# A change to a kernel

A Trainium2 kernel in Tile for eight cores. Each change is traced through the code before it is run; then its result is given, and at the end why.

## The inputs

From the reference program:

~~~python
kernel_name = 'mk_decoder_preln_d1_seqx_r8_4354c8'
~~~

The reference program's inputs, by name, type and shape, before any split over the cores:

~~~text
x: bfloat16 [4, 256, 256]
ctx_1024: bfloat16 [4, 256, 128]
L0_attn_w_atten: bfloat16 [768, 256]
L0_attn_w_proj: bfloat16 [256, 256]
L0_xattn_Wq: bfloat16 [128, 128]
L0_xattn_bq: bfloat16 [128]
L0_xattn_Wk: bfloat16 [128, 128]
L0_xattn_bk: bfloat16 [128]
L0_ffn_W_up: bfloat16 [1024, 256]
L0_ffn_W_gate: bfloat16 [1024, 256]
L0_ffn_W_down: bfloat16 [256, 1024]
~~~

## The kernel

This version passes the check below.

~~~python
import numpy as np
import ml_dtypes
import concourse.bass as bass
from concourse import mybir
from concourse.replica_groups import get_cc_xor_peer_info
BF = mybir.dt.bfloat16
F32 = mybir.dt.float32
I16 = mybir.dt.int16
A = mybir.AluOpType
ACT = mybir.ActivationFunctionType
X = mybir.AxisListType.X
ET = mybir.EngineType
NEG = -1.0e30
def input_shard_spec():
    b = ("core_a", "core_b")
    c = b + ("hbm",)
    return {
        "x": (b, None, None),
        "ctx_1024": (b, None, None),
        "L0_ffn_W_up": (c, None),
        "L0_ffn_W_gate": (c, None),
        "L0_ffn_W_down": (None, c),
    }
def _consts():
    p = np.arange(128)
    theta = 10000.0 ** (-(2.0 * (p % 8)) / 16.0)
    ang = theta[:, None] * np.arange(256)[None, :]
    rope = np.concatenate([np.cos(ang), np.sin(ang)], axis=1)
    mb = np.where(np.arange(129)[None, :] > 2 * (p % 64)[:, None] + 1, NEG, 0.0)
    pm = ((p // 8) % 4)[:, None] == np.arange(4)[None, :]
    b = ml_dtypes.bfloat16
    return mb.astype(b), rope.astype(b), pm.astype(np.float32)
def kernel(tc, ins, outs):
    nc = tc.nc
    out = outs[0]
    mb_np, rope_np, pm_np = _consts()
    mb_d = nc.inline_tensor(mb_np, name="k_mask")
    rope_d = nc.inline_tensor(rope_np, name="k_rope")
    pm_d = nc.inline_tensor(pm_np, name="k_parity")
    with (
        tc.sbuf_pool(name="sb", bufs=1) as sb,
        tc.psum_pool(name="psW", bufs=1) as psW,
        tc.psum_pool(name="psA", bufs=3) as psA,
        tc.psum_pool(name="psS", bufs=4) as psS,
        tc.manual_schedule(engines={ET.PE, ET.Activation, ET.DVE, ET.Pool, ET.SP}),
    ):
        def bank(name, shape, dt=F32):
            return psA.tile(shape, dt, name=name, tag="m")
        def sbank(name, shape, dt=F32):
            return psS.tile(shape, dt, name=name, tag="s")
        T = lambda name, shape, dt=BF: sb.tile(shape, dt, name=name)
        mm = nc.tensor.matmul
        trn = nc.tensor.transpose
        ts, tt, stt = nc.vector.tensor_scalar, nc.vector.tensor_tensor, nc.vector.scalar_tensor_tensor
        act = nc.scalar.activation
        vcopy, scopy, pcopy = nc.vector.tensor_copy, nc.scalar.copy, nc.gpsimd.tensor_copy
        x_sb = T("x_sb", [128, 2, 256])
        ctx = T("ctx", [128, 2, 128])
        wq = T("wq", [128, 128])
        wk = T("wk", [128, 128])
        wT = T("wT", [128, 2, 768])
        wpT = T("wpT", [128, 2, 256])
        rope_t = T("rope_t", [128, 512])
        bq = T("bq", [128, 1])
        pm = T("pm", [128, 4], F32)
        mb = T("mb", [128, 129])
        wp = T("wp", [128, 2, 256])
        ws = T("ws", [128, 3, 256])
        wsT = [T(f"wsT{m}", [128, 2, 128] if m < 2 else [128, 256]) for m in range(3)]
        ffn = [ins["L0_ffn_W_up"], ins["L0_ffn_W_gate"], ins["L0_ffn_W_down"]]
        nc.sync.dma_start(out=x_sb[:, 0, :], in_=ins["x"][0, 0:128, :])
        nc.scalar.dma_start(out=x_sb[:, 1, :], in_=ins["x"][0, 128:256, :])
        nc.scalar.preload_act_table_set("natural_log_exp_and_others")
        nc.scalar.dma_start(out=ctx[:], in_=ins["ctx_1024"][0].rearrange("(a p) d -> p a d", p=128))
        for m in range(2):
            nc.scalar.dma_start(out=ws[:, m, :], in_=ffn[m][:, :])
        nc.sync.dma_start_transpose(out=wT[:], in_=ins["L0_attn_w_atten"][:, :])
        for m in range(3):
            nc.sync.dma_start_transpose(out=wsT[m][:], in_=ffn[m][:, :])
        wsrc = T("wsrc", [128, 512])
        eps = T("eps", [128, 1], F32)
        nc.vector.memset(wsrc[:], 0.0)
        nc.vector.memset(eps[:], 1e-5)
        onec = T("onec", [128, 1])
        ones = T("ones", [128, 128], F32)
        part = T("part", [128, 4], F32)
        nc.vector.memset(part[:], 0.0)
        nc.vector.memset(onec[:], 1.0)
        nc.vector.memset(ones[:], 1.0)
        every = T("every", [128, 8, 256])
        nc.vector.memset(every[:, 1:8, :], 0.0)
        ident = T("ident", [128, 128])
        nc.gpsimd.memset(ident[:], 0.0)
        nc.gpsimd.affine_select(out=ident[:], in_=ident[:], compare_op=A.not_equal, fill=1.0, base=0, pattern=[[-1, 128]], channel_multiplier=1)
        nc.gpsimd.dma_start(out=ws[:, 2, :].rearrange("p (a e) -> p a e", a=2), in_=ffn[2].rearrange("(a p) e -> p a e", p=128))
        nc.gpsimd.dma_start(out=rope_t[:], in_=rope_d[:, :])
        nc.gpsimd.dma_start(out=wq[:], in_=ins["L0_xattn_Wq"][:, :])
        nc.gpsimd.dma_start(out=wk[:], in_=ins["L0_xattn_Wk"][:, :])
        nc.gpsimd.dma_start(out=bq[:], in_=ins["L0_xattn_bq"].rearrange("(p o) -> p o", o=1))
        nc.gpsimd.dma_start(out=pm[:], in_=pm_d[:, :])
        nc.gpsimd.dma_start(out=mb[:], in_=mb_d[:, :])
        nc.gpsimd.dma_start(out=wp[:], in_=ins["L0_attn_w_proj"].rearrange("(a p) d -> p a d", p=128))
        h_po = nc.gpsimd.snap(nc.gpsimd.partition_id() % 2)
        cosk, sink = rope_t[:, 0:256], rope_t[:, 256:512]
        vx = T("vx", [128, 2, 16, 17])
        XA = T("XA", [128, 2, 256])
        XI = T("XI", [128, 2, 256])
        RM = T("RM", [128, 2, 256])
        msk = T("msk", [128, 128])
        sel = T("sel", [128, 64])
        ropq = T("ropq", [128, 2, 128])
        pcopy(sel[:], ident[:, bass.ds(h_po, 64, 2)])
        for i in range(2):
            pcopy(ropq[:, i, :], rope_t[:, i * 256 : i * 256 + 256][:, bass.ds(h_po, 128, 2)])
        pcopy(msk[:], mb[:, bass.ds(1 - h_po, 128)])
        nc.gpsimd.memset(vx[:, :, :, 16:17], 1.0)
        nc.gpsimd.memset(XI[:], 0.0)
        for i in range(2):
            pcopy(XI[:, i, 128 * i : 128 * i + 128], ident[:])
        wb = [psW.tile([128, 512], F32, name="wb", tag="w")]
        def warm(n, w=512):
            for _ in range(n):
                mm(wb[0][:, 0:w], lhsT=wsrc[:, 0:128], rhs=wsrc[:, 0:w], start=True, stop=True)
        warm(3)
        h_pe = nc.tensor.snap(nc.tensor.partition_id() % 2)
        warm(5)
        st1 = T("st1", [128, 2, 6], F32)
        mv1 = T("mv1", [128, 2, 2], F32)
        rs1 = [T(f"rs1{i}", [128, 1], F32) for i in range(2)]
        xn = [T(f"xn{i}", [128, 256]) for i in range(2)]
        ctxT = T("ctxT", [128, 256], F32)
        g32 = T("g32", [128, 129], F32)
        t32 = T("t32", [128, 256], F32)
        xT = T("xT", [128, 2, 2, 128])
        for i in range(2):
            nc.vector.bn_stats(st1[:, i, :], x_sb[:, i, :])
            nc.vector.bn_aggr(mv1[:, i, :], st1[:, i, :])
            act(rs1[i][:], mv1[:, i, 1:2], ACT.Ln, bias=eps[:, 0:1])
            act(rs1[i][:], rs1[i][:], ACT.Exp, scale=-0.5)
        for i in range(2):
            ts(xn[i][:], x_sb[:, i, :], mv1[:, i, 0:1], rs1[i][:], op0=A.subtract, op1=A.mult)
        aw = T("aw", [128, 768])
        p_x = [bank(f"p_x{t}", [128, 2, 128], BF) for t in range(2)]
        p_ct = bank("p_ct", [128, 256], BF)
        def xtrans(t):
            for d in range(2):
                trn(p_x[t][:, d, :], xn[t][:, d * 128 : d * 128 + 128], ident[:])
        xtrans(0)
        scopy(xT[:, 0], p_x[0][:])
        xtrans(1)
        vcopy(xT[:, 1], p_x[1][:])
        for i in range(2):
            trn(p_ct[:, i * 128 : i * 128 + 128], ctx[:, i, :], ident[:])
        scopy(ctxT[:], p_ct[:])
        ts(aw[:].bitcast(I16), ws[:].rearrange("p a b -> p (a b)").bitcast(I16), 0x7FFF, None, op0=A.bitwise_and)
        qp = bank("p_q", [128, 2, 128])
        for e in range(2):
            for d in range(2):
                mm(qp[:, e, :].rearrange("p (t q) -> p t q", t=2), lhsT=wT[:, d, e:256:2], rhs=xT[:, :, d, bass.ds(h_pe, 64, 2)], start=(d == 0), stop=(d == 1))
        kp = bank("p_k", [128, 2, 256])
        for e in range(2):
            for d in range(2):
                mm(kp[:, e, :].rearrange("p (t q) -> p t q", t=2), lhsT=wT[:, d, 256 + e : 512 : 2], rhs=xT[:, :, d, :], start=(d == 0), stop=(d == 1))
        qs = T("qs", [128, 2, 128])
        ks = T("ks", [128, 2, 256])
        scopy(qs[:], qp[:])
        for e in range(2):
            scopy(ks[:, e, :], kp[:, e, :])
        asum = T("asum", [128, 3], F32)
        sums = T("sums", [128, 8, 4], F32)
        p_ab = sbank("p_ab", [128, 4])
        for m in range(3):
            for b in range(2):
                mm(p_ab[:, m : m + 1], lhsT=aw[:, m * 256 + b * 128 : m * 256 + b * 128 + 128], rhs=onec[:], start=(m == 0 and b == 0), stop=(m == 2 and b == 1), skip_group_check=True)
        vcopy(asum[:], p_ab[:, 0:3])
        vp = bank("p_v", [128, 2, 256])
        for t in range(2):
            for d in range(2):
                mm(vp[:, t, :], lhsT=xT[:, t, d, :], rhs=wT[:, d, 512:768], start=(d == 0), stop=(d == 1))
        p_tot = sbank("p_tot", [128, 4])
        mm(p_tot[:, 0:3], lhsT=ones[:], rhs=asum[:], start=True, stop=True)
        p_g = sbank("p_g", [128, 129])
        mm(p_g[:, 0:128], lhsT=wq[:], rhs=wk[:], start=True, stop=False, skip_group_check=True)
        mm(p_g[:, 128:129], lhsT=wk[:], rhs=bq[:], start=False, stop=True, skip_group_check=True)
        scopy(g32[:], p_g[:])
        qT = T("qT", [128, 2, 128])
        kT = T("kT", [128, 2, 256])
        qm = [T(f"qm{pr}", [128, 2, 2, 128]) for pr in range(2)]
        def rope(dst, src, c, s, n, nm):
            a, b = T("ra" + nm, [128, 2, n]), T("rb" + nm, [128, 2, n])
            tt(a[:], src[:], c.unsqueeze(1).to_broadcast([128, 2, n]), op=A.mult)
            tt(b[:], src[:], s.unsqueeze(1).to_broadcast([128, 2, n]), op=A.mult)
            if nm == "q":
                vcopy(part[:, 0:3], p_tot[:, 0:3])
            tt(dst[:, 0, :], a[:, 0, :], b[:, 1, :], op=A.subtract)
            tt(dst[:, 1, :], a[:, 1, :], b[:, 0, :], op=A.add)
        rope(qT, qs, ropq[:, 0, :], ropq[:, 1, :], 128, "q")
        with tc.collective(replica_groups=[list(range(8))], shared_outs=[sums[:]], sems=1) as cc:
            (recv,) = cc.sems
            cc.remote_dma_broadcast_einops(sums[:], part[:], remote_sem=recv, repeat="R p f -> S p R f")
            cc.wait_inc(recv, 16, acquire=[sums[:]])
        for a in range(2):
            act(qm[0][:, :, a, :], qT[:], ACT.Copy, scale=pm[:, a : a + 1])
        scopy(vx[:, :, :, 0:16], vp[:].rearrange("p t (h d) -> p t h d", d=16))
        p_wp = sbank("p_wp", [128, 2, 256], BF)
        for c in range(2):
            for n in range(2):
                trn(p_wp[:, c, n * 128 : n * 128 + 128], wp[:, n, c * 128 : c * 128 + 128], ident[:])
        scopy(wpT[:], p_wp[:])
        warm(1)
        p_t = bank("p_t", [128, 256])
        mm(p_t[:], lhsT=g32[:, 0:128], rhs=ctxT[:], start=True, stop=True)
        rope(kT, ks, cosk, sink, 256, "k")
        for a in range(2):
            ts(qm[1][:, :, a, :], qT[:], pm[:, 2 + a : 3 + a], None, op0=A.mult)
        ts(t32[:], p_t[:], g32[:, 128:129], None, op0=A.add)
        idr = ident[:, 0:64].unsqueeze(1).to_broadcast([128, 2, 64])
        a2 = lambda ap: ap.rearrange("p (a q) -> p a q", a=2)
        def s_mask(s):
            mm(a2(s[:, 0:256])[:, :, 0:64], lhsT=msk[:], rhs=idr, start=True, stop=False, skip_group_check=True)
            mm(a2(s[:, 256:384]), lhsT=msk[:], rhs=idr, start=False, stop=False, skip_group_check=True)
        def s_qk(pr, js, ss):
            for e in range(2):
                for j, s in zip(js, ss):
                    r = slice(32 * j, 32 * j + 32)
                    mm(a2(s[:, 0:256]), lhsT=kT[r, e, 0:128], rhs=qm[pr][r, e, :, :], start=False, stop=False, skip_group_check=True)
            for e in range(2):
                for j, s in zip(js, ss):
                    r = slice(32 * j, 32 * j + 32)
                    mm(a2(s[:, 256:384]), lhsT=kT[r, e, 128:256], rhs=qm[pr][r, e, :, 64:128], start=False, stop=(e == 1), skip_group_check=True)
        PT = [[T(f"PT{pr}{j}", [128, 384]) for j in range(4)] for pr in range(2)]
        def s_exp(pr, j, s):
            act(PT[pr][j][:], s[:], ACT.Exp, scale=0.25)
        S0 = [sbank("s", [128, 384]) for _ in range(4)]
        for s in S0:
            s_mask(s)
        warm(1)
        s_qk(0, range(4), S0)
        for j in range(4):
            s_exp(0, j, S0[j])
        en = bank("p_en", [128, 2, 256])
        for i in range(2):
            mm(en[:, i, :], lhsT=t32[:, i * 128 : i * 128 + 128], rhs=ctxT[:], start=True, stop=True)
        nmx = T("nmx", [128, 2], F32)
        ea = T("ea", [128, 2, 256])
        es = T("es", [128, 2], F32)
        er = T("er", [128, 2], F32)
        tot = T("tot", [128, 3], F32)
        scl = T("scl", [128, 3], F32)
        inv = T("inv", [128, 3], F32)
        sgd = T("sgd", [128, 1], F32)
        ti = T("ti", [128, 3, 256], I16)
        tw = [T("twug", [128, 512]), T("twd", [128, 256])]
        tug = T("tug", [128, 8, 2, 2, 128])
        td = T("td", [128, 8, 256])
        nc.vector.tensor_reduce(tot[:], sums[:, :, 0:3].rearrange("p r m -> p m r"), axis=X, op=A.add)
        ts(scl[:], tot[:], 1.0 / 262144.0, 1e-8, op0=A.mult, op1=A.add)
        nc.vector.reciprocal(inv[:], scl[:])
        def tern(m):
            src = wsT[m][:].rearrange("p c e -> p (c e)") if m < 2 else wsT[m][:]
            ts(ti[:, m, :], src, inv[:, m : m + 1], -1.0, op0=A.mult, op1=A.max)
        tern(0)
        tern(1)
        ts(tw[0][:], ti[:, 0:2, :].rearrange("p m f -> p (m f)"), 1.0, None, op0=A.min)
        nc.vector.tensor_reduce(nmx[:], en[:], axis=X, op=A.max, negate=True)
        tern(2)
        ts(tw[1][:], ti[:, 2, :], 1.0, None, op0=A.min)
        with tc.collective(replica_groups=[list(range(8))], shared_outs=[tug[:], td[:]], sems=2) as cc:
            cc.remote_dma_broadcast_einops(tug[:].rearrange("p r m c e -> p r (m c e)"), tw[0][:], remote_sem=cc.sems[0], repeat="R p f -> S p R f")
            cc.remote_dma_broadcast_einops(td[:], tw[1][:], remote_sem=cc.sems[1], repeat="R p f -> S p R f")
            cc.wait_inc(cc.sems[0], 16, acquire=[tug[:]])
            cc.wait_inc(cc.sems[1], 16, acquire=[td[:]])
        def s1(g):
            ss = [sbank("s", [128, 384]) for _ in range(2)]
            for s in ss:
                s_mask(s)
            s_qk(1, (2 * g, 2 * g + 1), ss)
            return ss
        yp = None
        def av(pr, j):
            for a in range(2):
                h = 4 * j + 2 * pr + a
                mm(yp[:, h, :], lhsT=PT[pr][j][:, a * 128 : a * 128 + 128], rhs=vx[:, 0, h, :], start=(pr == 0 and j == 0 and a == 0), stop=False, skip_group_check=True)
            for a in range(2):
                h = 4 * j + 2 * pr + a
                mm(yp[64:128, h, :], lhsT=PT[pr][j][:, 256 + a * 64 : 320 + a * 64], rhs=vx[:, 1, h, :], start=False, stop=(pr == 1 and j == 3 and a == 1), skip_group_check=True)
        wb[0] = psW.tile([128, 512], F32, name="wb3", tag="w")
        ss0 = s1(0)
        warm(1)
        for j in range(2):
            s_exp(1, j, ss0[j])
        p_xo = bank("p_xo", [128, 2, 128])
        for n in range(2):
            for t in range(2):
                mm(p_xo[:, n, t * 64 : t * 64 + 64], lhsT=x_sb[:, t, n * 128 : n * 128 + 128], rhs=sel[:], start=(n == 0 and t == 0), stop=(n == 1 and t == 1), skip_group_check=True)
        xoT = T("xoT", [128, 2, 128])
        vcopy(xoT[:], p_xo[:])
        yp = psW.tile([128, 16, 17], F32, name="p_y", tag="w")
        av(0, 0)
        av(0, 1)
        ss1 = s1(1)
        for i in range(2):
            act(ea[:, i, :], en[:, i, :], ACT.Exp, bias=nmx[:, i : i + 1], accum_out=es[:, i : i + 1])
        for j in range(2):
            s_exp(1, 2 + j, ss1[j])
        av(0, 2)
        av(0, 3)
        wb[0] = bank("wb2", [128, 512])
        warm(2)
        nc.vector.reciprocal(er[:], es[:])
        dg = T("dg", [128, 2, 128])
        for i in range(2):
            ts(dg[:, i, :], ident[:], er[:, i : i + 1], None, op0=A.mult)
        pat = bank("p_at", [128, 2, 256])
        for n in range(2):
            for m in range(2):
                mm(pat[:, n, m * 128 : m * 128 + 128], lhsT=ea[:, m, n * 128 : n * 128 + 128], rhs=dg[:, m, :], start=(n == 0 and m == 0), stop=(n == 1 and m == 1), skip_group_check=True)
        vcopy(XA[:], pat[:])
        accX = sbank("accX", [128, 256])
        accA = sbank("accA", [128, 256])
        av(1, 0)
        for n in range(2):
            mm(accX[:], lhsT=xoT[:, n, :], rhs=XI[:, n, :], start=(n == 0), stop=False, skip_group_check=True)
        av(1, 1)
        av(1, 2)
        p_m = bank("p_m", [128, 2, 256])
        for c in range(2):
            for n in range(2):
                mm(p_m[:, c, :], lhsT=wp[:, n, c * 128 : c * 128 + 128], rhs=XA[:, n, :], start=(n == 0), stop=(n == 1))
        scopy(RM[:], p_m[:])
        av(1, 3)
        yn = T("yn", [128, 256])
        yT = T("yT", [128, 2, 128])
        rl = T("rl", [128, 16], F32)
        def ynorm(c):
            hs = slice(c * 8, c * 8 + 8)
            nc.vector.reciprocal(rl[:, hs], yp[:, hs, 16])
            tt(yn[:, c * 128 : c * 128 + 128].rearrange("p (h d) -> p h d", d=16), yp[:, hs, 0:16], rl[:, hs].unsqueeze(2).to_broadcast([128, 8, 16]), op=A.mult)
        def ytrans(c):
            p = bank("p_yT", [128, 128], BF)
            trn(p[:], yn[:, c * 128 : c * 128 + 128], ident[:])
            vcopy(yT[:, c, :], p[:])
        def yproj(c):
            mm(accX[:], lhsT=yT[:, c, :], rhs=wpT[:, c, :], start=False, stop=(c == 1), skip_group_check=True)
        def yprojA(c):
            mm(accA[:], lhsT=yT[:, c, :], rhs=RM[:, c, :], start=False, stop=(c == 1), skip_group_check=True)
        ynorm(0)
        ytrans(0)
        for n in range(2):
            mm(accA[:], lhsT=xoT[:, n, :], rhs=XA[:, n, :], start=(n == 0), stop=False, skip_group_check=True)
        ynorm(1)
        yproj(0)
        ytrans(1)
        yprojA(0)
        yprojA(1)
        yproj(1)
        warm(1)
        def bn(src, nm):
            st = T("st" + nm, [128, 6], F32)
            mv = T("mv" + nm, [128, 2], F32)
            nc.vector.bn_stats(st[:], src)
            nc.vector.bn_aggr(mv[:], st[:])
            return mv
        def rstd(mv, nm):
            rs = T("rs" + nm, [128, 1], F32)
            act(rs[:], mv[:, 1:2], ACT.Ln, bias=eps[:, 0:1])
            act(rs[:], rs[:], ACT.Exp, scale=-0.5)
            return rs
        ok = T("ok", [128, 2, 16], F32)
        nok = T("nok", [128, 2], F32)
        okb = T("okb", [128, 16], F32)
        okj = T("okj", [128, 16], F32)
        oki = T("oki", [128, 1], mybir.dt.int32)
        nc.gpsimd.tensor_scalar(ok[:, 0, :], rl[:], 1e-30, None, op0=A.is_gt)
        nc.gpsimd.tensor_scalar(ok[:, 1, :], rl[:], 1e20, None, op0=A.is_lt)
        nc.gpsimd.tensor_tensor(okb[:], ok[:, 0, :], ok[:, 1, :], op=A.mult)
        p_ok = bank("p_ok", [128, 16])
        xAs = T("xAs", [128, 256], F32)
        jk = T("jk", [128, 256], F32)
        sv = T("sv", [128, 8], F32)
        c_ = lambda i: sv[:, i : i + 1]
        mv3 = T("mv3", [128, 2], F32)
        rs3 = T("rs3", [128, 1], F32)
        x2p = T("x2p", [128, 256], F32)
        x3 = T("x3", [128, 256])
        mv2 = bn(accX[:], "2")
        scopy(xAs[:], accA[:])
        mm(p_ok[:], lhsT=ones[:], rhs=okb[:], start=True, stop=True)
        rs2 = rstd(mv2, "2")
        mvA = bn(xAs[:], "A")
        act(okj[:], p_ok[:], ACT.Copy, accum_out=nok[:, 0:1])
        nc.gpsimd.tensor_scalar(c_(3), mv2[:, 1:2], 1e-5, None, op0=A.add)
        nc.gpsimd.tensor_tensor(c_(4), mvA[:, 1:2], rs2[:], op=A.mult)
        nc.gpsimd.tensor_scalar(c_(5), c_(4), 128.0, None, op0=A.mult)
        nc.gpsimd.tensor_copy(oki[:], nok[:, 0:1])
        stt(jk[:], xAs[:], mvA[:, 0:1], accX[:], op0=A.subtract, op1=A.mult, accum_out=c_(0))
        ts(c_(2), c_(0), c_(5), rs2[:, 0:1], op0=A.add, op1=A.mult)
        act(rs3[:], c_(2), ACT.Ln, scale=1.0 / 128.0, bias=c_(3))
        act(rs3[:], rs3[:], ACT.Exp, scale=-0.5)
        ts(mv3[:, 0:1], mvA[:, 0:1], rs2[:, 0:1], mv2[:, 0:1], op0=A.mult, op1=A.add)
        stt(x2p[:], xAs[:], rs2[:, 0:1], accX[:], op0=A.mult, op1=A.add)
        n_ok = nc.values_load(oki[0:1, 0:1], engines=(ET.PE, ET.Activation, ET.DVE), min_val=0, max_val=2048)
        tt(sgd[:], scl[:, 1:2], scl[:, 2:3], op=A.mult)
        ts(x3[:], x2p[:], mv3[:, 0:1], rs3[:, 0:1], op0=A.subtract, op1=A.mult)
        p3 = bank("p_x3", [128, 2, 128], BF)
        for d in range(2):
            trn(p3[:, d, :], x3[:, d * 128 : d * 128 + 128], ident[:])
        x3T = T("x3T", [128, 2, 128])
        vcopy(x3T[:], p3[:])
        m2 = T("m2", [128, 1], F32)
        x2 = T("x2", [128, 256], F32)
        nc.gpsimd.tensor_tensor(m2[:], mv2[:, 0:1], rs2[:], op=A.mult)
        nc.gpsimd.tensor_scalar(x2[:], x2p[:], m2[:, 0:1], None, op0=A.subtract)
        def redo():
            rmk = T("rmk", [128, 256])
            nc.vector.memset(rmk[0:64, 128:256], NEG)
            nc.vector.memset(rmk[64:128, 0:128], 0.0)
            vcopy(rmk[0:64, 0:128], msk[0:64, :])
            vcopy(rmk[64:128, 128:256], msk[64:128, :])
            y2 = psW.tile([128, 16, 17], F32, name="r_y", tag="w")
            sc = T("r_sc", [128, 256], F32)
            nm = T("r_nm", [128, 2], F32)
            P = T("r_P", [128, 256])
            Pt = T("r_Pt", [128, 2, 128])
            for h in range(16):
                j, pr, a = h // 4, h // 2 % 2, h % 2
                r = slice(32 * j, 32 * j + 32)
                s = sbank("r_s", [128, 256])
                mm(s[:], lhsT=ident[:], rhs=rmk[:], start=True, stop=False, skip_group_check=True)
                for e in range(2):
                    mm(s[:], lhsT=qm[pr][r, e, a, :], rhs=kT[r, e, :], start=False, stop=(e == 1), skip_group_check=True)
                scopy(sc[:], s[:])
                nc.vector.tensor_reduce(nm[:, 0:1], sc[:], axis=X, op=A.max, negate=True)
                ts(nm[:, 1:2], nm[:, 0:1], 0.25, None, op0=A.mult)
                act(P[:], sc[:], ACT.Exp, scale=0.25, bias=nm[:, 1:2])
                p = bank("r_p", [128, 2, 128], BF)
                for t in range(2):
                    trn(p[:, t, :], P[:, t * 128 : t * 128 + 128], ident[:])
                scopy(Pt[:], p[:])
                for t in range(2):
                    mm(y2[:, h, :], lhsT=Pt[:, t, :], rhs=vx[:, t, h, :], start=(h == 0 and t == 0), stop=(h == 15 and t == 1), skip_group_check=True)
            ys = T("r_ys", [128, 16, 17], F32)
            scopy(ys[:], y2[:])
            nc.vector.reciprocal(rl[:], ys[:, :, 16])
            tt(yn[:].rearrange("p (h d) -> p h d", d=16), ys[:, :, 0:16], rl[:].unsqueeze(2).to_broadcast([128, 16, 16]), op=A.mult)
            p = bank("r_p", [128, 2, 128], BF)
            for c in range(2):
                trn(p[:, c, :], yn[:, c * 128 : c * 128 + 128], ident[:])
            scopy(yT[:], p[:])
            x1s = T("r_x1", [128, 256], F32)
            for dst, w0, w1 in ((x1s, XI, wpT), (xAs, XA, RM)):
                acc = sbank("r_acc", [128, 256])
                for n in range(2):
                    mm(acc[:], lhsT=xoT[:, n, :], rhs=w0[:, n, :], start=(n == 0), stop=False, skip_group_check=True)
                for c in range(2):
                    mm(acc[:], lhsT=yT[:, c, :], rhs=w1[:, c, :], start=False, stop=(c == 1), skip_group_check=True)
                scopy(dst[:], acc[:])
            mvr = bn(x1s[:], "r2")
            rsr = rstd(mvr, "r2")
            stt(x2p[:], xAs[:], rsr[:, 0:1], x1s[:], op0=A.mult, op1=A.add)
            mr = T("r_m", [128, 1], F32)
            tt(mr[:], mvr[:, 0:1], rsr[:], op=A.mult)
            ts(x2[:], x2p[:], mr[:, 0:1], None, op0=A.subtract)
            mvq = bn(x2p[:], "r3")
            rsq = rstd(mvq, "r3")
            ts(x3[:], x2p[:], mvq[:, 0:1], rsq[:, 0:1], op0=A.subtract, op1=A.mult)
            p = bank("r_p", [128, 2, 128], BF)
            for d in range(2):
                trn(p[:, d, :], x3[:, d * 128 : d * 128 + 128], ident[:])
            scopy(x3T[:], p[:])
        with tc.If(n_ok != 2048, preferred_fallthrough_block=False, name="guard"):
            redo()
        hT = [T(f"hT{g}", [128, 2, 128]) for g in range(4)]
        sl_ = [T(f"silu{g}", [128, 2, 128]) for g in range(4)]
        po = psW.tile([128, 256], F32, name="p_o", tag="w")
        def down(g):
            for e in (2 * g, 2 * g + 1):
                mm(po[:], lhsT=hT[g][:, e % 2, :], rhs=td[:, e, :], start=(e == 0), stop=(e == 7))
        for g in range(4):
            u = [sbank("up", [128, 2, 128]), bank("gp", [128, 2, 128])]
            for k in range(2):
                for e in range(2):
                    for d in range(2):
                        mm(u[k][:, e, :], lhsT=tug[:, 2 * g + e, k, d, :], rhs=x3T[:, d, :], start=(d == 0), stop=(d == 1))
            act(sl_[g][:], u[0][:], ACT.Silu, scale=scl[:, 0:1])
            tt(hT[g][:], u[1][:], sl_[g][:], op=A.mult)
            if g > 1:
                down(g - 2)
        down(2)
        down(3)
        stt(every[:, 0, :], po[:], sgd[:, 0:1], x2[:], op0=A.mult, op1=A.add)
        with tc.collective(replica_groups=[list(range(8))], shared_outs=[every[:, 1:8, :]], sems=1) as cc:
            (recv,) = cc.sems
            for arm in tc.SwitchCoreId([ET.Pool], n=128):
                r = arm.logical % 8
                if r:
                    peer = get_cc_xor_peer_info(arm.logical, r, node_id_4=arm.node_id_4)
                    cc.remote_dma(every[:, r, :], every[:, 0, :], remote_sem=recv, pid=peer.peer_pid, routing_id=peer.peer_routing_id, dma_engine_mask=peer.peer_dma_mask)
                else:
                    cc.wait_entry_barrier(synchronizes=[every[:, 1:8, :]])
                    peers = [get_cc_xor_peer_info(arm.logical + k, k, node_id_4=arm.node_id_4) for k in range(1, 8)]
                    cc.wait_inc(recv, sum(p.peer_dma_mask.bit_count() for p in peers), acquire=[every[:, 1:8, :]])
        ev = every[:].rearrange("p (b h) d -> p b (h d)", h=2)
        ov = out[:, :, :].rearrange("b (p h) d -> p b (h d)", h=2)
        nc.sync.dma_start(out=ov[0:64], in_=ev[0:64])
        nc.scalar.dma_start(out=ov[64:128], in_=ev[64:128])
~~~

## The check

Each version is built for the chip and then run in the instruction-level simulator with its race detector on. The run must end, and the outputs must be finite and agree with the reference within bounds. A version can fail by a data race, a semaphore race, a deadlock, NaN or inf, wrong values, a read of memory that it has not written, or a refusal by the build. The simulator fills memory that was never written with NaN and refuses most reads of bytes that still belong to an earlier tile. Tile gives a tile its slot at its first write; tiles of one tag take their slots in the order in which the code first writes them, while other ready work may be reordered; a deadlock over slots is found when the kernel is built.

## Change 1, to the kernel above

~~~diff
--- before.py
+++ after.py
@@ -202,18 +202,13 @@
         for a in range(2):
             act(qm[0][:, :, a, :], qT[:], ACT.Copy, scale=pm[:, a : a + 1])
         scopy(vx[:, :, :, 0:16], vp[:].rearrange("p t (h d) -> p t h d", d=16))
-        p_wp = sbank("p_wp", [128, 2, 256], BF)
-        for c in range(2):
-            for n in range(2):
-                trn(p_wp[:, c, n * 128 : n * 128 + 128], wp[:, n, c * 128 : c * 128 + 128], ident[:])
-        scopy(wpT[:], p_wp[:])
         warm(1)
         p_t = bank("p_t", [128, 256])
         mm(p_t[:], lhsT=g32[:, 0:128], rhs=ctxT[:], start=True, stop=True)
         rope(kT, ks, cosk, sink, 256, "k")
         for a in range(2):
             ts(qm[1][:, :, a, :], qT[:], pm[:, 2 + a : 3 + a], None, op0=A.mult)
-        ts(t32[:], p_t[:], g32[:, 128:129], None, op0=A.add)
+        act(t32[:], p_t[:], ACT.Identity, bias=g32[:, 128:129])
         idr = ident[:, 0:64].unsqueeze(1).to_broadcast([128, 2, 64])
         a2 = lambda ap: ap.rearrange("p (a q) -> p a q", a=2)
         def s_mask(s):
@@ -239,8 +234,11 @@
         for j in range(4):
             s_exp(0, j, S0[j])
         en = bank("p_en", [128, 2, 256])
-        for i in range(2):
+        def escore(i):
             mm(en[:, i, :], lhsT=t32[:, i * 128 : i * 128 + 128], rhs=ctxT[:], start=True, stop=True)
+            nc.vector.tensor_reduce(nmx[:, i : i + 1], en[:, i, :], axis=X, op=A.max, negate=True)
+        def eexp(i):
+            act(ea[:, i, :], en[:, i, :], ACT.Exp, bias=nmx[:, i : i + 1], accum_out=es[:, i : i + 1])
         nmx = T("nmx", [128, 2], F32)
         ea = T("ea", [128, 2, 256])
         es = T("es", [128, 2], F32)
@@ -253,16 +251,24 @@
         tw = [T("twug", [128, 512]), T("twd", [128, 256])]
         tug = T("tug", [128, 8, 2, 2, 128])
         td = T("td", [128, 8, 256])
+        def tern(m):
+            src = wsT[m][:].rearrange("p c e -> p (c e)") if m < 2 else wsT[m][:]
+            ts(ti[:, m, :], src, inv[:, m : m + 1], -1.0, op0=A.mult, op1=A.max)
+        def s1(g):
+            ss = [sbank("s", [128, 384]) for _ in range(2)]
+            for s in ss:
+                s_mask(s)
+            s_qk(1, (2 * g, 2 * g + 1), ss)
+            return ss
+        escore(0)
+        ss0 = s1(0)
         nc.vector.tensor_reduce(tot[:], sums[:, :, 0:3].rearrange("p r m -> p m r"), axis=X, op=A.add)
         ts(scl[:], tot[:], 1.0 / 262144.0, 1e-8, op0=A.mult, op1=A.add)
         nc.vector.reciprocal(inv[:], scl[:])
-        def tern(m):
-            src = wsT[m][:].rearrange("p c e -> p (c e)") if m < 2 else wsT[m][:]
-            ts(ti[:, m, :], src, inv[:, m : m + 1], -1.0, op0=A.mult, op1=A.max)
         tern(0)
         tern(1)
         ts(tw[0][:], ti[:, 0:2, :].rearrange("p m f -> p (m f)"), 1.0, None, op0=A.min)
-        nc.vector.tensor_reduce(nmx[:], en[:], axis=X, op=A.max, negate=True)
+        escore(1)
         tern(2)
         ts(tw[1][:], ti[:, 2, :], 1.0, None, op0=A.min)
         with tc.collective(replica_groups=[list(range(8))], shared_outs=[tug[:], td[:]], sems=2) as cc:
@@ -270,12 +276,6 @@
             cc.remote_dma_broadcast_einops(td[:], tw[1][:], remote_sem=cc.sems[1], repeat="R p f -> S p R f")
             cc.wait_inc(cc.sems[0], 16, acquire=[tug[:]])
             cc.wait_inc(cc.sems[1], 16, acquire=[td[:]])
-        def s1(g):
-            ss = [sbank("s", [128, 384]) for _ in range(2)]
-            for s in ss:
-                s_mask(s)
-            s_qk(1, (2 * g, 2 * g + 1), ss)
-            return ss
         yp = None
         def av(pr, j):
             for a in range(2):
@@ -284,51 +284,39 @@
             for a in range(2):
                 h = 4 * j + 2 * pr + a
                 mm(yp[64:128, h, :], lhsT=PT[pr][j][:, 256 + a * 64 : 320 + a * 64], rhs=vx[:, 1, h, :], start=False, stop=(pr == 1 and j == 3 and a == 1), skip_group_check=True)
-        wb[0] = psW.tile([128, 512], F32, name="wb3", tag="w")
-        ss0 = s1(0)
-        warm(1)
-        for j in range(2):
-            s_exp(1, j, ss0[j])
         p_xo = bank("p_xo", [128, 2, 128])
         for n in range(2):
             for t in range(2):
                 mm(p_xo[:, n, t * 64 : t * 64 + 64], lhsT=x_sb[:, t, n * 128 : n * 128 + 128], rhs=sel[:], start=(n == 0 and t == 0), stop=(n == 1 and t == 1), skip_group_check=True)
         xoT = T("xoT", [128, 2, 128])
         vcopy(xoT[:], p_xo[:])
+        for j in range(2):
+            s_exp(1, j, ss0[j])
+        ss1 = s1(1)
+        for i in range(2):
+            eexp(i)
+        for j in range(2):
+            s_exp(1, 2 + j, ss1[j])
         yp = psW.tile([128, 16, 17], F32, name="p_y", tag="w")
         av(0, 0)
         av(0, 1)
-        ss1 = s1(1)
-        for i in range(2):
-            act(ea[:, i, :], en[:, i, :], ACT.Exp, bias=nmx[:, i : i + 1], accum_out=es[:, i : i + 1])
-        for j in range(2):
-            s_exp(1, 2 + j, ss1[j])
+        p_wp = bank("p_wp", [128, 2, 256], BF)
+        for c in range(2):
+            for n in range(2):
+                trn(p_wp[:, c, n * 128 : n * 128 + 128], wp[:, n, c * 128 : c * 128 + 128], ident[:])
+        vcopy(wpT[:], p_wp[:])
+        dg = T("dg", [128, 2, 128])
+        pat = bank("p_at", [128, 2, 256])
+        def attT(m):
+            nc.vector.reciprocal(er[:, m : m + 1], es[:, m : m + 1])
+            ts(dg[:, m, :], ident[:], er[:, m : m + 1], None, op0=A.mult)
+            for n in range(2):
+                mm(pat[:, m, n * 128 : n * 128 + 128], lhsT=ea[:, m, n * 128 : n * 128 + 128], rhs=dg[:, m, :], start=(m == 0 and n == 0), stop=(m == 1 and n == 1), skip_group_check=True)
+            vcopy(XA[:, :, m * 128 : m * 128 + 128], pat[:, m, :].rearrange("p (n q) -> p n q", n=2))
         av(0, 2)
         av(0, 3)
-        wb[0] = bank("wb2", [128, 512])
-        warm(2)
-        nc.vector.reciprocal(er[:], es[:])
-        dg = T("dg", [128, 2, 128])
-        for i in range(2):
-            ts(dg[:, i, :], ident[:], er[:, i : i + 1], None, op0=A.mult)
-        pat = bank("p_at", [128, 2, 256])
-        for n in range(2):
-            for m in range(2):
-                mm(pat[:, n, m * 128 : m * 128 + 128], lhsT=ea[:, m, n * 128 : n * 128 + 128], rhs=dg[:, m, :], start=(n == 0 and m == 0), stop=(n == 1 and m == 1), skip_group_check=True)
-        vcopy(XA[:], pat[:])
-        accX = sbank("accX", [128, 256])
-        accA = sbank("accA", [128, 256])
         av(1, 0)
-        for n in range(2):
-            mm(accX[:], lhsT=xoT[:, n, :], rhs=XI[:, n, :], start=(n == 0), stop=False, skip_group_check=True)
         av(1, 1)
-        av(1, 2)
-        p_m = bank("p_m", [128, 2, 256])
-        for c in range(2):
-            for n in range(2):
-                mm(p_m[:, c, :], lhsT=wp[:, n, c * 128 : c * 128 + 128], rhs=XA[:, n, :], start=(n == 0), stop=(n == 1))
-        scopy(RM[:], p_m[:])
-        av(1, 3)
         yn = T("yn", [128, 256])
         yT = T("yT", [128, 2, 128])
         rl = T("rl", [128, 16], F32)
@@ -344,16 +332,32 @@
             mm(accX[:], lhsT=yT[:, c, :], rhs=wpT[:, c, :], start=False, stop=(c == 1), skip_group_check=True)
         def yprojA(c):
             mm(accA[:], lhsT=yT[:, c, :], rhs=RM[:, c, :], start=False, stop=(c == 1), skip_group_check=True)
+        accX = sbank("accX", [128, 256])
+        for n in range(2):
+            mm(accX[:], lhsT=xoT[:, n, :], rhs=XI[:, n, :], start=(n == 0), stop=False, skip_group_check=True)
+        attT(0)
         ynorm(0)
         ytrans(0)
+        attT(1)
+        av(1, 2)
+        accA = sbank("accA", [128, 256])
         for n in range(2):
             mm(accA[:], lhsT=xoT[:, n, :], rhs=XA[:, n, :], start=(n == 0), stop=False, skip_group_check=True)
+        yproj(0)
+        av(1, 3)
+        p_m = bank("p_m", [128, 2, 256])
+        for c in range(2):
+            for n in range(2):
+                mm(p_m[:, c, :], lhsT=wp[:, n, c * 128 : c * 128 + 128], rhs=XA[:, n, :], start=(n == 0), stop=(n == 1))
+        for c in range(2):
+            scopy(RM[:, c, :], p_m[:, c, :])
         ynorm(1)
-        yproj(0)
+        wb[0] = sbank("wb2", [128, 512])
+        warm(1)
         ytrans(1)
         yprojA(0)
+        yproj(1)
         yprojA(1)
-        yproj(1)
         warm(1)
         def bn(src, nm):
             st = T("st" + nm, [128, 6], F32)
@@ -374,7 +378,7 @@
         nc.gpsimd.tensor_scalar(ok[:, 0, :], rl[:], 1e-30, None, op0=A.is_gt)
         nc.gpsimd.tensor_scalar(ok[:, 1, :], rl[:], 1e20, None, op0=A.is_lt)
         nc.gpsimd.tensor_tensor(okb[:], ok[:, 0, :], ok[:, 1, :], op=A.mult)
-        p_ok = bank("p_ok", [128, 16])
+        p_ok = sbank("p_ok", [128, 16])
         xAs = T("xAs", [128, 256], F32)
         jk = T("jk", [128, 256], F32)
         sv = T("sv", [128, 8], F32)
@@ -386,8 +390,13 @@
         mv2 = bn(accX[:], "2")
         scopy(xAs[:], accA[:])
         mm(p_ok[:], lhsT=ones[:], rhs=okb[:], start=True, stop=True)
+        def gate(m):
+            mm(wb[0][:, 0 : m.shape[-1]], lhsT=ones[:], rhs=m, start=True, stop=True)
         rs2 = rstd(mv2, "2")
+        warm(2)
         mvA = bn(xAs[:], "A")
+        gate(mvA[:])
+        warm(3)
         act(okj[:], p_ok[:], ACT.Copy, accum_out=nok[:, 0:1])
         nc.gpsimd.tensor_scalar(c_(3), mv2[:, 1:2], 1e-5, None, op0=A.add)
         nc.gpsimd.tensor_tensor(c_(4), mvA[:, 1:2], rs2[:], op=A.mult)
@@ -399,6 +408,8 @@
         act(rs3[:], rs3[:], ACT.Exp, scale=-0.5)
         ts(mv3[:, 0:1], mvA[:, 0:1], rs2[:, 0:1], mv2[:, 0:1], op0=A.mult, op1=A.add)
         stt(x2p[:], xAs[:], rs2[:, 0:1], accX[:], op0=A.mult, op1=A.add)
+        gate(c_(2))
+        warm(3)
         n_ok = nc.values_load(oki[0:1, 0:1], engines=(ET.PE, ET.Activation, ET.DVE), min_val=0, max_val=2048)
         tt(sgd[:], scl[:, 1:2], scl[:, 2:3], op=A.mult)
         ts(x3[:], x2p[:], mv3[:, 0:1], rs3[:, 0:1], op0=A.subtract, op1=A.mult)
~~~

### Trace

1. Hunks in order.
 - The early `p_wp` block (tag "s") goes. `t32` is now written by `act(..., ACT.Identity, bias=g32[:, 128:129])` instead of DVE.
 - `en` is filled by `escore(i)`, with one `nmx` column each; `eexp(i)` is defined.
 - `tern` and `s1` are defined earlier; `escore(0)` and `ss0 = s1(0)` precede the `sums` reduction, `escore(1)` follows `tern(1)`.
 - `wb3` (tag "w") and its warm go. `ss1` and all exps precede `p_y`.
 - `p_wp` returns as a tag "m" bank, evacuated by DVE. `pat` becomes `attT(m)` with a new layout.
 - `accX`, `accA`, `p_m`, `av(1,2)`, `av(1,3)`, `ynorm` and `ytrans` are interleaved anew.
 - `wb2` and `p_ok` move to tag "s". `gate` matmuls and warms are added.

2. `act` Identity. Input `p_t` is fp32 PSUM, output `t32` fp32 SBUF, bias a [128,1] fp32 column of `g32`, which `scopy(g32[:], p_g[:])` wrote earlier. All are legal for ScalarE. Is the function in the active table set? The Trainium skill's ScalarE page lists copy and identity as filler in every set. The result `p_t + bias` equals the old `op0=A.add`.

3. Names and closures. `escore` is defined above `nmx = T(...)`, and `eexp` above `ea` and `es`. Does a call precede the assignments? The first call, `escore(0)`, stands below `nmx`, `ea`, `es` and `td`, so the closure cells are filled. `tern` reads `inv`, written before `tern(0)`. `accX` and `accA` are assigned before `yproj(0)` and `yprojA(0)`. `yp` is assigned before `av(0, 0)`.

4. Tag "m", three slots, first-write order: p_x0, p_x1, p_ct, p_q, p_k, p_v, p_t, p_en, p_xo, p_wp, p_at, p_yT0, p_m, p_yT1, p_x3, then r_p and gp. It is enough that for each the tile three places back is finished by instructions earlier in the code.
 - p_en follows p_k: `scopy(ks[:, e, :], ...)` is earlier. p_xo follows p_v: `scopy(vx...)` is earlier. p_wp follows p_t: the `t32` act is earlier.
 - p_at follows p_en: its last readers are the two `eexp` calls, before `av(0, 0)`.
 - p_yT0 follows p_xo (`vcopy(xoT...)`, earlier). p_m follows p_wp (`vcopy(wpT...)`, earlier).
 - p_yT1 comes three places after p_at: the `vcopy(XA...)` of `attT(1)` is earlier. p_x3 comes three places after p_yT0, read by `ytrans(0)`'s `vcopy`.
 No first write waits on a later instruction.

5. Tag "s", four slots: p_ab, p_tot, p_g, S0[0..3], ss0[0..1], ss1[0..1], accX, accA, wb2, p_ok, then r_s or up.
 - S0[1..3] follow p_ab (`vcopy(asum...)`), p_tot (`vcopy(part...)` inside `rope` "q") and p_g, all read earlier.
 - ss0[0], ss0[1] follow S0[0], S0[1]; ss1 follows S0[2], S0[3]. The four `s_exp(0, j, ...)` are earlier.
 - accX and accA follow ss0; `s_exp(1, 0..1)` is earlier. wb2 and p_ok follow ss1; `s_exp(1, 2..3)` is earlier.
 Four tiles then live together: accX, accA, wb2, p_ok. Does a fifth come before one ends? The next "s" tiles are `r_s` and `up`. Before them stand the last uses: `stt(x2p...)` for accX, `scopy(xAs...)` for accA, `warm(3)` after `gate(c_(2))` for wb2, the `okj` act for p_ok. It fits. The [128,512] fp32 wb2 is 2048 bytes, one bank; the pools total 1+3+4 = 8 banks, unchanged.

6. Tag "w", one slot: wb, then p_y, then r_y or p_o. Does any `warm` use the first wb after `p_y` is written? The last such `warm(1)` stands before `s_qk(0, ...)`; the next follows `wb[0] = sbank("wb2", ...)`. No stale use remains.

7. Engine cycles around the middle. PE: escore(0), ss0, escore(1), p_xo, ss1, av. DVE: nmx0, tot (needs the remote `sums`), terns, nmx1, tw[1], xoT. ACT: t32, four exps, two ss0 exps, eexp(0), eexp(1), two ss1 exps. PE's escore(1) needs the bank after nmx0, which is ahead of the remote wait on DVE. nmx1 needs escore(1), which waits for nothing remote. eexp(0) shares its bank with nmx1 and follows it in code. There is no loop. The `sums` acquire still precedes the `tot` read, and the `tw` collective still follows both `tw` writes.

8. `en` bits. `escore(1)` uses start=True in the bank that holds en[:, 0]. Is en[:, 0] lost? The Trainium skill's PSUM page says first_mm clears bits, not data; the en[:, 0] group is complete and nothing adds to it again. `eexp(0)` reads intact values.

9. `attT` indices. Old: pat[:, n, m·128+q], copied straight to XA[:, n, m·128+q]. New: pat[:, m, n·128+q], and `XA[:, :, m * 128 : ...]` receives it rearranged as (n q). For m=1, n=0: pat[:, 1, 0:128] goes to XA[:, 0, 128:256], the same place. Bits: the only start is at m=0, n=0, clearing the whole 2 KiB bank; the remaining three matmuls hit clear columns and overwrite. The XA copy of m=0 reads midway, before m=1 writes; code order plus Tile's same-bank serialisation orders them, and the page allows a synchronised read mid-group.

10. `ynorm(0)` before `av(1, 2)`. Are heads 0..7 finished? h = 4j+2pr+a: av(0,0) gives 0,1; av(0,1) gives 4,5; av(1,0) gives 2,3; av(1,1) gives 6,7. All eight have both key halves. `av(1, 2)` writes 10,11 and `av(1, 3)` 14,15 with start=False; av(0,2) and av(0,3) did 8,9,12,13. Columns 10,11,14,15 are clear, since no matmul wrote them after the one start, so they overwrite first and the 64:128 matmul adds second. The first matmul of each head covers 128 partitions, so that order is right. `ynorm(1)` follows av(1,3). Reads and writes of p_y between DVE and PE follow code order, same tile.

11. PE/DVE loop in the tail. PE: accX, pat m=0, trn yT0, pat m=1, av(1,2), accA, yproj(0), av(1,3), p_m, warm, trn yT1. DVE: er0, dg0, XA m=0, ynorm(0), yT0, er1, dg1, XA m=1, ynorm(1), yT1. Each wait points backwards. `accA` and `p_m` read all of XA after both halves. `RM` is written in halves before `yprojA(0)`.
 accX: start at n=0, yproj(0), yproj(1) with stop. accA: start, yprojA(0), yprojA(1). `mv2 = bn(accX...)` and `scopy(xAs...)` come after both stops.
 `wpT` is written by `vcopy` from p_wp before `yproj(0)`; `wp` comes from its earlier DMA.

12. `gate`. lhsT `ones` is fp32, rhs `mvA[:]` [128,2] fp32 or `c_(2)` [128,1] fp32, written just above in each case. Output wb2 columns 0:2 or 0:1, never read. wb2's bank is alone in its slot, so start=True there clears no other group's bits. c_(2) comes from DVE's `ts` before the gate.

13. Weighing. No slot order, bit state or index fails. The riskiest new access is DVE's `ynorm(0)` reading p_y while the accumulation in its bank is still open; it is closed by heads 0..7 being complete after `av(1, 1)` and by same-bank ordering against `av(1, 2)`. A residual doubt is how strictly the check treats a read before stop, though `skip_group_check=True` stands on those matmuls. The forecast is a pass.

Verdict before the run: it passes the check (chance of passing: 87 in 100).

### Result

The version passed the check.

## Why change 1 passed

A near version read memory that it had not written, or went out of bounds:

~~~text
concourse.bass_interp.WorkerFailure: Worker process crashed during simulation: 1 (exit code 1), 2 (exit code 1), 3 (exit code 1), 7 (exit code 1), 8 (exit code 1)
Worker 1 raised RuntimeError: Attempt to read data for sbuf tensor mv3_497 (id: 92) accessed memory that's partially uninitialized
(The other workers' errors are in this exception's `raised`, and on stderr.)
~~~

From that version to this one:

~~~diff
--- before.py
+++ after.py
@@ -337,7 +337,7 @@
             mm(accX[:], lhsT=xoT[:, n, :], rhs=XI[:, n, :], start=(n == 0), stop=False, skip_group_check=True)
         attT(0)
-        attT(1)
         ynorm(0)
         ytrans(0)
+        attT(1)
         av(1, 2)
         accA = sbank("accA", [128, 256])
@@ -392,9 +392,9 @@
         mm(p_ok[:], lhsT=ones[:], rhs=okb[:], start=True, stop=True)
         def gate(m):
-            mm(wb[0][:, 0:2], lhsT=ones[:], rhs=m[:], start=True, stop=True)
+            mm(wb[0][:, 0 : m.shape[-1]], lhsT=ones[:], rhs=m, start=True, stop=True)
         rs2 = rstd(mv2, "2")
         warm(2)
         mvA = bn(xAs[:], "A")
-        gate(mvA)
+        gate(mvA[:])
         warm(3)
         act(okj[:], p_ok[:], ACT.Copy, accum_out=nok[:, 0:1])
@@ -409,5 +409,5 @@
         ts(mv3[:, 0:1], mvA[:, 0:1], rs2[:, 0:1], mv2[:, 0:1], op0=A.mult, op1=A.add)
         stt(x2p[:], xAs[:], rs2[:, 0:1], accX[:], op0=A.mult, op1=A.add)
-        gate(mv3)
+        gate(c_(2))
         warm(3)
         n_ok = nc.values_load(oki[0:1, 0:1], engines=(ET.PE, ET.Activation, ET.DVE), min_val=0, max_val=2048)
~~~

The easiest place to break is the new `gate` matmul, because it reads its whole operand at once, while the rest of the code reads a tile such as `mv3` only by the column it needs. Here `gate(mvA[:])` reads `mvA`, [128,2], which `bn` fills in full with `nc.vector.bn_aggr(mv[:], st[:])`. The other call, `gate(c_(2))`, reads one column, `sv[:, 2:3]`, and `ts(c_(2), c_(0), c_(5), rs2[:, 0:1], ...)` writes exactly that column above it. The width `0 : m.shape[-1]` makes the output match: two columns, then one.

The near version shows what this prevents. It had `rhs=m[:]` with `wb[0][:, 0:2]` and called `gate(mv3)`. `mv3` is [128, 2], yet only `ts(mv3[:, 0:1], ...)` writes it before that call, so column 1 was unwritten. The message names this tile: a read of `mv3_497` that is "partially uninitialized". The deciding rule comes from the check as stated and the message: a plain matmul's read must cover only written bytes, even when the result is discarded, as it is in `wb2`.

The result also needs the rest of the reordering to hold. `ynorm(0)` reads heads 0 to 7 of `p_y`, all complete after `av(1, 1)`, and each tag's next tile waits only on instructions earlier in the code. The simulator pass settles nothing about the chip; that is not run.

The trace in hindsight. The forecast was right. Step 12 decided the place the near version broke: it names `ts` as the writer of `c_(2)` and gives both rhs widths, though it does not name the writer of `mvA`. Step 13 ranked `ynorm(0)` as the riskiest access, while the near run failed at `gate`.

Step 7 has one false order: "terns, nmx1, tw[1]". The code gives `tern(0)`, `tern(1)`, `tw[0]`, `escore(1)` with its `nmx` column, `tern(2)`, `tw[1]`; its conclusion stands. The slot counts of steps 4 and 5 and the head numbers of step 10 recount correctly.

The pass settles step 13's doubt for the build and simulator: reading `p_y` before its last `stop` is accepted. No step rested on left-out lines.

To carry over. When a change adds a dummy matmul that reads a small statistics tile only to pace the engine, check column by column that every element of its operand is written before it, even if the result is never read.
